# A change to a kernel

A Trainium2 kernel in raw Bass. Each change is traced through the code before it is run; then its result is given, and at the end why.

## The inputs

The reference program's inputs, by name, type and shape:

~~~text
x: float32 [32, 256, 128]
L0_tok_filt: float32 [8, 128]
L0_tok_W_k: float32 [1024, 64]
L0_tok_b_k: float32 [64]
L0_attn_Wq: float32 [64, 64]
L0_attn_bq: float32 [64]
L0_attn_Wk: float32 [64, 64]
L0_attn_bk: float32 [64]
L0_attn_Wv: float32 [64, 64]
L0_attn_bv: float32 [64]
L0_attn_Wo: float32 [64, 64]
L0_attn_bo: float32 [64]
L0_ffn_Wg: float32 [64, 8]
L0_ffn_bg: float32 [8]
L0_ffn_bias: float32 [8]
L0_ffn_W1: float32 [8, 64, 128]
L0_ffn_b1: float32 [8, 128]
L0_ffn_W2: float32 [8, 128, 64]
L0_ffn_b2: float32 [8, 64]
~~~

## The kernel

This version passes the check below.

~~~python
from contextlib import ExitStack
import numpy as np
import concourse.bass as bass
from concourse import mybir
F32 = mybir.dt.float32
F32R = mybir.dt.float32r
U32 = mybir.dt.uint32
ALU = mybir.AluOpType
ACT = mybir.ActivationFunctionType
AX = mybir.AxisListType
SEQS, LEN, DIN = 32, 256, 128
TAPS, D = 8, 64
WIN = LEN - TAPS
HALF = WIN // 2
PAIR = 2
GROUPS = SEQS // PAIR
TOK = PAIR * WIN
EXPERTS, HID = 8, 128
EPAIRS = EXPERTS // 2
CHUNKS = 2 * PAIR
VCOLS = PAIR * D + 4
EPS = 1e-5
EXP_LN_SET = 6
KSCALE = D ** -0.5
HTAPS = TAPS // 2
SPAN = WIN + HTAPS
C_BTOK, C_BQ, C_BK, C_BO, C_B1, C_B2, C_FILT, C_BV = 0, 1, 2, 3, 4, 12, 16, 24
NCOLS = 25
R_BG, R_BIAS, R_QK0, R_IOTA = 0, 32, 64, 68
NROWS = 100
K_ID, K_CENTER, K_MEAN, K_FOLD = 0, 128, 256, 384
NCONST = K_FOLD + D
def audio_tower(nc, xt, wtok, cols, const, wqk, wv, wot, rows, bdg, w1, w2, out, weights_dram):
    ctx = ExitStack()
    with ctx:
        def sb(name, shape, dt=F32):
            return ctx.enter_context(nc.sbuf_tensor(name, shape, dt))
        def bank(name):
            return ctx.enter_context(nc.psum_tensor(name, [128, 512], F32))
        def sem(name):
            return ctx.enter_context(nc.semaphore(name))
        wtok_sb = sb("wtok_sb", [128, TAPS, D])
        wconv = sb("wconv", [128, HTAPS, 2, D])
        wconv_hi = sb("wconv_hi", [128, HTAPS, 2 * D], F32R)
        wconv_lo = sb("wconv_lo", [128, HTAPS, 2 * D], F32R)
        col = sb("col", [128, NCOLS])
        row = sb("row", [128, NROWS])
        cst = sb("cst", [128, NCONST])
        bqk = sb("bqk", [128, 1])
        eps = sb("eps", [128, 1])
        warm = sb("warm", [128, 128])
        wqk_sb = sb("wqk_sb", [128, 2 * D])
        wqk_s = sb("wqk_s", [128, 2 * D])
        wqk_hi = sb("wqk_hi", [128, 2 * D], F32R)
        wqk_lo = sb("wqk_lo", [128, 2 * D], F32R)
        wv_sb = sb("wv_sb", [D, D])
        wot_sb = sb("wot_sb", [D, D])
        bv_wide = sb("bv_wide", [D, 128])
        wval = sb("wval", [128, VCOLS])
        bval = sb("bval", [128, VCOLS])
        wg_sb = sb("wg_sb", [128, 2 * EXPERTS])
        w1_sb = sb("w1_sb", [128, EXPERTS, HID])
        w1_hi = sb("w1_hi", [128, EXPERTS, HID], F32R)
        w1_lo = sb("w1_lo", [128, EXPERTS, HID], F32R)
        w2_sb = sb("w2_sb", [HID, EXPERTS, D])
        ident = cst[:, K_ID:K_ID + 128]
        center = cst[:, K_CENTER:K_CENTER + 128]
        meanof = cst[:, K_MEAN:K_MEAN + 128]
        fold = cst[:, K_FOLD:K_FOLD + D]
        x_sb = [sb(f"x{i}", [128, PAIR, LEN]) for i in range(2)]
        x_hi = sb("x_hi", [128, PAIR, LEN], F32R)
        x_lo = sb("x_lo", [128, PAIR, LEN], F32R)
        late = sb("late", [D, PAIR, WIN])
        hsum = sb("hsum", [128, WIN])
        h = [sb(f"h{i}", [128, WIN]) for i in range(2)]
        h2 = [sb(f"h2_{i}", [128, WIN]) for i in range(3)]
        sq = [sb(f"sq{i}", [128, WIN]) for i in range(2)]
        lnv = [sb(f"lnv{i}", [128, WIN]) for i in range(2)]
        rstd = [sb(f"rstd{i}", [128, WIN]) for i in range(2)]
        xn = sb("xn", [128, WIN])
        xn2 = sb("xn2", [128, WIN])
        ts = sb("ts", [128, TOK], F32R)
        xs = [sb(f"xs{i}", [128, TOK], F32R) for i in range(2)]
        qs = sb("qs", [128, TOK], F32R)
        kk = sb("kk", [128, 2, TOK], F32R)
        v_sb = sb("v_sb", [128, 2, VCOLS])
        kmask = sb("kmask", [128, 2, PAIR])
        mask = sb("mask", [128, 2, PAIR])
        nmax = sb("nmax", [128, PAIR, 2])
        psum_p = sb("psum_p", [128, PAIR, 2])
        rsum = sb("rsum", [128, PAIR, 2])
        rmask = sb("rmask", [128, PAIR, 2])
        p_sb = [sb(f"p{b}", [128, 2, WIN]) for b in range(PAIR)]
        pt_sb = [sb(f"pt{b}", [128, 2, WIN]) for b in range(PAIR)]
        lg = sb("lg", [128, CHUNKS, EXPERTS])
        top = sb("top", [128, CHUNKS, 8])
        topi = sb("topi", [128, CHUNKS, 8], U32)
        gbias = sb("gbias", [128, CHUNKS * EXPERTS])
        topf = sb("topf", [128, CHUNKS, 2])
        dlt = sb("dlt", [128, CHUNKS])
        eg = sb("eg", [128, CHUNKS])
        den = sb("den", [128, CHUNKS])
        gw1 = sb("gw1", [128, CHUNKS])
        gw2 = sb("gw2", [128, CHUNKS])
        oh1 = sb("oh1", [128, CHUNKS, EXPERTS])
        oh2 = sb("oh2", [128, CHUNKS, EXPERTS])
        cw1 = sb("cw1", [128, CHUNKS, EXPERTS])
        cw2 = sb("cw2", [128, CHUNKS, EXPERTS])
        cw = sb("cw", [128, EXPERTS, CHUNKS])
        ct_sb = sb("ct_sb", [CHUNKS * EXPERTS, HALF])
        cb = sb("cb", [128, EPAIRS, TOK])
        hid = [sb(f"hid{i}", [128, TOK]) for i in range(4)]
        acc = [sb(f"acc{i}", [128, TOK]) for i in range(2)]
        total = sb("total", [128, TOK])
        bank_h = [bank("bank_h0"), bank("bank_h1")]
        bank_y = [bank("bank_y0"), bank("bank_y1")]
        bank_s = [bank("bank_s0"), bank("bank_s1")]
        bank_a = bank("bank_a")
        bank_b = bank("bank_b")
        par_conv = sem("par_conv")
        par_const = sem("par_const")
        par_attn = sem("par_attn")
        par_moe = sem("par_moe")
        warm_ready = sem("warm_ready")
        set_pool = sem("set_pool")
        set_conv = sem("set_conv")
        set_dve = sem("set_dve")
        set_pe = sem("set_pe")
        passed = sem("passed")
        x_in = [sem("x_in0"), sem("x_in1")]
        o_out = [sem("o_out0"), sem("o_out1"), sem("o_out2")]
        xh_ready = sem("xh_ready")
        xl_ready = sem("xl_ready")
        conv_done = sem("conv_done")
        late_ready = sem("late_ready")
        hsum_ready = sem("hsum_ready")
        h_ready = sem("h_ready")
        cen = [sem("cen1"), sem("cen2")]
        sqr = [sem("sqr1"), sem("sqr2")]
        var = [sem("var1"), sem("var2")]
        lnd = [sem("lnd1"), sem("lnd2")]
        rsd = [sem("rsd1"), sem("rsd2")]
        xn_ready = sem("xn_ready")
        xn2_ready = sem("xn2_ready")
        thi = sem("thi")
        tlo = sem("tlo")
        xhi = sem("xhi")
        xlo = sem("xlo")
        qk_done = sem("qk_done")
        qkh_ready = sem("qkh_ready")
        qkl_ready = sem("qkl_ready")
        k_copied = sem("k_copied")
        v_done = sem("v_done")
        v_ready = sem("v_ready")
        kmask_ready = sem("kmask_ready")
        mask_ready = sem("mask_ready")
        sc_done = sem("sc_done")
        nmax_ready = sem("nmax_ready")
        ex_ready = sem("ex_ready")
        rs_ready = sem("rs_ready")
        rm_ready = sem("rm_ready")
        p_ready = sem("p_ready")
        pt_done = sem("pt_done")
        pt_ready = sem("pt_ready")
        pv_done = sem("pv_done")
        h2_ready = sem("h2_ready")
        gate_done = sem("gate_done")
        topk = sem("topk")
        dlt_ready = sem("dlt_ready")
        eg_ready = sem("eg_ready")
        ct_done = sem("ct_done")
        ct_ready = sem("ct_ready")
        cb_in = [sem("cb_in0"), sem("cb_in1")]
        ct_stored = sem("ct_stored")
        l1_done = sem("l1_done")
        hid_ready = [sem("hid_even"), sem("hid_odd")]
        y_done = sem("y_done")
        acc_ready = sem("acc_ready")
        sum_ready = sem("sum_ready")
        fin_done = sem("fin_done")
        out_ready = sem("out_ready")
        WARMUP = 12
        N_CONV, N_ATTN, N_MOE = 2, 5, 4
        TOPK = 10
        def after(eng, s, value):
            if value > 0:
                eng.wait_ge(s, value)
        def hold(eng, s, value):
            eng.wait_ge(s, value)
            eng.sem_inc(passed, 1)
        def after_hold(eng, s, value):
            if value > 0:
                hold(eng, s, value)
        def live(g):
            return 0 <= g < GROUPS
        def run(iteration):
            for t in range(-1, GROUPS + 4):
                iteration(t)
        def low_parts(eng, dst, src):
            eng.tensor_tensor(dst[D:128, 0:WIN], src[0:D, :], dst[0:D, 0:WIN].bitcast(F32), ALU.subtract)
            return eng.tensor_tensor(dst[0:D, WIN:TOK], src[D:128, :], dst[D:128, WIN:TOK].bitcast(F32),
                                     ALU.subtract)
        def add(eng, m, p):
            eng.wait_ge(acc_ready, 4 * m + p + 1)
            if p == 1:
                after(eng, fin_done, m)
                eng.tensor_tensor(total[:, :], acc[0][:, :], acc[1][:, :], ALU.add).then_inc(sum_ready, 1)
            else:
                eng.wait_ge(sum_ready, 3 * m + p - 1)
                eng.tensor_tensor(total[:, :], total[:, :], acc[p % 2][:, :], ALU.add).then_inc(sum_ready, 1)
        block = ctx.enter_context(nc.Block())
        @block.sync
        def _(sp):
            sp.dma_start(wtok_sb[:, :, :], wtok).then_inc(par_conv, 16)
            sp.dma_start(cst[:, :], const).then_inc(par_const, 16)
            for dst, src in ((wqk_sb[0:D, :], wqk), (wqk_sb[D:128, :], wqk), (wv_sb[:, :], wv), (wot_sb[:, :], wot),
                             (row[:, :], rows)):
                sp.dma_start(dst, src).then_inc(par_attn, 16)
            for dst, src in ((w1_sb[0:D, :, :], w1), (w1_sb[D:128, :, :], w1), (w2_sb[:, :, :], w2),
                             (wg_sb[:, :], bdg)):
                sp.dma_start(dst, src).then_inc(par_moe, 16)
            def store_weights(m):
                hold(sp, ct_ready, m + 1)
                for half in range(2):
                    after_hold(sp, cb_in[half], 32 * m)
                sp.dma_start(weights_dram.rearrange("e (j t) -> (e j) t", j=CHUNKS),
                             ct_sb[:, :]).then_inc(ct_stored, 16)
            def spread(m, half):
                if half == 0:
                    hold(sp, ct_stored, 16 * m + 16)
                    after_hold(sp, acc_ready, 4 * m)
                for s in range(2):
                    src = weights_dram.rearrange("(p s) t -> s p t", s=2)[s:s + 1, 2 * half:2 * half + 2, :]
                    sp.dma_start(cb[s * D:s * D + D, 2 * half:2 * half + 2, :],
                                 src.to_broadcast([D, 2, TOK])).then_inc(cb_in[half], 16)
            def load(d):
                after_hold(sp, xh_ready, d - 1)
                after_hold(sp, xl_ready, d - 1)
                sp.dma_start(x_sb[d % 2][:, :, :], xt[d]).then_inc(x_in[d % 2], 16)
            def copy_keys(n):
                hold(sp, qkl_ready, 2 * n + 2)
                sp.dma_start(kk[0:D, :, :].bitcast(F32), kk[D:128, :, :].bitcast(F32)).then_inc(k_copied, 16)
            def store(f):
                hold(sp, out_ready, f + 1)
                sp.dma_start(out[f], h2[f % 3][:, :]).then_inc(o_out[f % 3], 16)
            def iteration(t):
                c, m, f = t - 1, t - 3, t - 4
                if live(f):
                    spread(f, 1)
                if live(t + 1):
                    if t + 1 > 0:
                        load(t + 1)
                if live(m):
                    store_weights(m)
                    spread(m, 0)
                if live(f):
                    store(f)
                if live(c):
                    copy_keys(c)
            run(iteration)
            for i in range(3):
                sp.wait_ge(o_out[i], 16 * len(range(i, GROUPS, 3)))
        @block.gpsimd
        def _(pool):
            pool.memset(eps[:, :], EPS).then_inc(set_pool, 1)
            def scale(n, b):
                pool.wait_ge(rm_ready, 2 * n + b + 1)
                pool.tensor_tensor(p_sb[b][0:HALF, :, :], p_sb[b][0:HALF, :, :],
                                   rmask[0:HALF, b, :].unsqueeze(2).to_broadcast([HALF, 2, WIN]),
                                   ALU.mult).then_inc(p_ready, 1)
            def low_inputs(d):
                pool.wait_ge(xh_ready, d + 1)
                pool.tensor_tensor(x_lo[:, :, :], x_sb[d % 2][:, :, :], x_hi[:, :, :].bitcast(F32),
                                   ALU.subtract).then_inc(xl_ready, 1)
            def iteration(t):
                n, f = t - 2, t - 4
                if live(f):
                    add(pool, f, 1)
                if live(n):
                    scale(n, 0)
                    scale(n, 1)
                if live(f):
                    add(pool, f, 2)
                if live(t + 1):
                    low_inputs(t + 1)
            run(iteration)
        @block.scalar
        def _(act):
            act.add_instruction(mybir.InstLoadActFuncSet(
                name=nc.get_next_instruction_name(), engine=mybir.EngineType.Activation, ins=[], outs=[],
                act_func_set_id=EXP_LN_SET))
            act.dma_start(col[:, :], cols).then_inc(par_conv, 16)
            act.dma_start(x_sb[0][:, :, :], xt[0]).then_inc(x_in[0], 16)
            def exps(n, b):
                act.wait_ge(nmax_ready, 2 * n + b + 1)
                after(act, pt_done, 2 * n + b - 1)
                after(act, rs_ready, 2 * n + b - 1)
                for i in range(2):
                    last = act.activation(p_sb[b][0:HALF, i, :], bank_s[b][0:HALF, i * WIN:(i + 1) * WIN], ACT.Exp,
                                          bias=nmax[0:HALF, b, i:i + 1], accum_out=psum_p[0:HALF, b, i:i + 1])
                last.then_inc(ex_ready, 1)
            def relu(m, e):
                p, s = e // 2, e % 2
                act.wait_ge(l1_done, 8 * m + e + 1)
                after(act, y_done, 4 * m + p - 1)
                act.activation(hid[2 * (p % 2) + s][:, :], bank_h[s][:, 0:TOK], ACT.Relu,
                               bias=col[:, C_B1 + e:C_B1 + e + 1]).then_inc(hid_ready[s], 1)
            def square(g, which, src):
                act.wait_ge(cen[which], g + 1)
                after(act, var[which], g)
                act.activation(sq[which][:, :], src[:, 0:WIN], ACT.Square).then_inc(sqr[which], 1)
            def log_variance(g, which, src):
                act.wait_ge(var[which], g + 1)
                act.activation(lnv[which][:, :], src[:, WIN:2 * WIN], ACT.Ln, bias=eps[:, :]).then_inc(lnd[which], 1)
            def inverse_deviation(g, which, used):
                act.wait_ge(lnd[which], g + 1)
                after(act, used, g)
                act.activation(rstd[which][:, :], lnv[which][:, :], ACT.Exp, scale=-0.5).then_inc(rsd[which], 1)
            def high_parts(dst, src):
                act.activation(dst[0:D, 0:WIN], src[0:D, :], ACT.Copy)
                return act.activation(dst[D:128, WIN:TOK], src[D:128, :], ACT.Copy)
            def turned(n, b):
                act.wait_ge(pt_done, 2 * n + b + 1)
                after(act, pv_done, n)
                act.activation(pt_sb[b][0:HALF, :, :], bank_s[b][0:HALF, 0:TOK].rearrange("p (a b) -> p a b", a=2),
                               ACT.Copy).then_inc(pt_ready, 1)
            def later_taps(c):
                act.wait_ge(conv_done, c + 1)
                after(act, hsum_ready, c)
                act.activation(late[:, :, :],
                               bank_a[D:128, 0:PAIR * SPAN].rearrange("p (a b) -> p a b", a=PAIR)[:, :, HTAPS:SPAN],
                               ACT.Identity, bias=col[D:128, C_BTOK:C_BTOK + 1]).then_inc(late_ready, 1)
            def high_queries(c):
                act.wait_ge(qk_done, c + 1)
                after(act, sc_done, 2 * c)
                act.activation(qs[0:D, :], bank_b[0:D, 0:TOK], ACT.Identity, bias=bqk[0:D, :])
            def high_keys(c):
                act.activation(kk[D:128, 0, :], bank_b[D:128, 0:TOK], ACT.Identity,
                               bias=bqk[D:128, :]).then_inc(qkh_ready, 1)
            act.wait_ge(par_conv, 16 * N_CONV)
            act.wait_ge(set_pool, 1)
            def high_inputs(d):
                act.wait_ge(x_in[d % 2], 8 * (d - d % 2) + 16)
                after(act, conv_done, d)
                act.activation(x_hi[:, :, :], x_sb[d % 2][:, :, :], ACT.Copy).then_inc(xh_ready, 1)
            def high_tokens(c):
                act.wait_ge(xn_ready, c + 1)
                after(act, qk_done, c)
                high_parts(ts, xn).then_inc(thi, 1)
            def high_tokens_2(n):
                act.wait_ge(xn2_ready, n + 1)
                after(act, l1_done, 8 * (n - 1))
                high_parts(xs[n % 2], xn2).then_inc(xhi, 1)
            def rectify(d):
                act.wait_ge(hsum_ready, d + 1)
                after(act, h2_ready, d - 1)
                act.activation(h[d % 2][:, :], hsum[:, :], ACT.Relu).then_inc(h_ready, 1)
            def gate_exp(n):
                act.wait_ge(dlt_ready, n + 1)
                act.activation(eg[0:HALF, :], dlt[0:HALF, :], ACT.Exp).then_inc(eg_ready, 1)
            def iteration(t):
                d, c, n, m, f = t, t - 1, t - 2, t - 3, t - 4
                if live(n):
                    exps(n, 0)
                if live(f):
                    relu(f, 7)
                if live(n):
                    exps(n, 1)
                if live(c):
                    high_tokens(c)
                if live(d):
                    later_taps(d)
                if live(m):
                    relu(m, 0)
                    relu(m, 1)
                if live(n):
                    turned(n, 0)
                    turned(n, 1)
                if live(d + 1):
                    high_inputs(d + 1)
                if live(m):
                    relu(m, 2)
                if live(c):
                    high_queries(c)
                if live(m):
                    relu(m, 3)
                if live(c):
                    high_keys(c)
                if live(n):
                    square(n, 1, bank_s[0])
                if live(m):
                    relu(m, 4)
                if live(d):
                    rectify(d)
                if live(n):
                    log_variance(n, 1, bank_s[0])
                    inverse_deviation(n, 1, xn2_ready)
                if live(d):
                    square(d, 0, bank_b)
                if live(m):
                    relu(m, 5)
                    relu(m, 6)
                if live(n):
                    high_tokens_2(n)
                if live(d):
                    log_variance(d, 0, bank_b)
                if live(n):
                    gate_exp(n)
                if live(d):
                    inverse_deviation(d, 0, xn_ready)
            run(iteration)
        @block.vector
        def _(dve):
            dve.memset(warm[:, :], 0.0).then_inc(warm_ready, 1)
            dve.wait_ge(par_conv, 16 * N_CONV)
            dve.tensor_tensor(wconv[:, :, :, :], wtok_sb[:, :, :].rearrange("p (s f) k -> p f s k", s=2),
                              col[:, C_FILT:C_FILT + TAPS].rearrange("p (s f) -> p f s", s=2).unsqueeze(3)
                              .to_broadcast([128, HTAPS, 2, D]), ALU.mult).then_inc(set_conv, 1)
            dve.wait_ge(set_conv, 1)
            wide_w = wconv[:, :, :, :].rearrange("p f s k -> p f (s k)")
            dve.tensor_copy(wconv_hi[:, :, :], wide_w).then_inc(set_conv, 1)
            dve.wait_ge(set_conv, 2)
            dve.tensor_tensor(wconv_lo[:, :, :], wide_w, wconv_hi[:, :, :].bitcast(F32),
                              ALU.subtract).then_inc(set_conv, 1)
            def attention_parameters():
                dve.wait_ge(par_attn, 16 * N_ATTN)
                dve.tensor_copy(bqk[0:D, :], col[0:D, C_BQ:C_BQ + 1])
                dve.tensor_scalar(bqk[D:128, :], col[D:128, C_BK:C_BK + 1], KSCALE, None, ALU.mult)
                dve.tensor_copy(bv_wide[:, :], col[0:D, C_BV:C_BV + 1].to_broadcast([D, 128]))
                dve.tensor_copy(wqk_s[:, 0:D], wqk_sb[:, 0:D])
                dve.tensor_scalar(wqk_s[:, D:], wqk_sb[:, D:], KSCALE, None, ALU.mult).then_inc(set_dve, 1)
                dve.wait_ge(set_dve, 1)
                dve.tensor_copy(wqk_hi[:, :], wqk_s[:, :])
                dve.memset(wval[:, :], 0.0).then_inc(set_dve, 1)
                dve.wait_ge(set_dve, 2)
                dve.tensor_tensor(wqk_lo[:, :], wqk_s[:, :], wqk_hi[:, :].bitcast(F32), ALU.subtract)
                for j in range(2):
                    rows_j = slice(j * D, j * D + D)
                    dve.tensor_copy(wval[rows_j, 128 + j:129 + j], wqk_sb[rows_j, 0:1])
                    dve.tensor_copy(wval[rows_j, 130 + j:131 + j], wqk_sb[rows_j, D:D + 1])
                dve.tensor_tensor(gbias[:, :], row[:, R_BG:R_BG + 32], row[:, R_BIAS:R_BIAS + 32], ALU.add)
                dve.tensor_copy(bval[:, PAIR * D:VCOLS], row[:, R_QK0:R_QK0 + 4]).then_inc(set_dve, 1)
            def value_weights():
                dve.wait_ge(set_pe, 1)
                for b in range(PAIR):
                    rows_b = slice(b * D, b * D + D)
                    dve.tensor_copy(wval[rows_b, b * D:b * D + D], bank_y[0][rows_b, 0:D])
                    last = dve.tensor_copy(bval[:, b * D:b * D + D], bank_y[0][:, D:2 * D])
                last.then_inc(set_dve, 1)
            def expert_parameters():
                dve.wait_ge(par_moe, 16 * N_MOE)
                dve.tensor_copy(w1_hi[:, :, :], w1_sb[:, :, :]).then_inc(set_dve, 1)
                dve.wait_ge(set_dve, 5)
                dve.tensor_tensor(w1_lo[:, :, :], w1_sb[:, :, :], w1_hi[:, :, :].bitcast(F32),
                                  ALU.subtract).then_inc(set_dve, 1)
            def weigh(m, p):
                dve.wait_ge(y_done, 4 * m + p + 1)
                dve.wait_ge(cb_in[p // 2], 32 * m + 32)
                after(dve, sum_ready, 3 * m + (-1, 0, 1, 1)[p])
                dve.scalar_tensor_tensor(out=acc[p % 2][:, :], in0=bank_y[p % 2][:, 0:TOK],
                                         scalar=col[:, C_B2 + p:C_B2 + p + 1], in1=cb[:, p, :], op0=ALU.add,
                                         op1=ALU.mult).then_inc(acc_ready, 1)
            def rowmax(n, b):
                dve.wait_ge(sc_done, 2 * n + b + 1)
                after(dve, ex_ready, 2 * n + b - 1)
                dve.tensor_reduce(nmax[0:HALF, b, :], bank_s[b][0:HALF, 0:TOK].rearrange("p (a b) -> p a b", a=2),
                                  AX.X, ALU.max, negate=True).then_inc(nmax_ready, 1)
            def recip(n, b):
                dve.wait_ge(ex_ready, 2 * n + b + 1)
                after(dve, p_ready, 2 * n + b - 1)
                dve.reciprocal(rsum[0:HALF, b, :], psum_p[0:HALF, b, :]).then_inc(rs_ready, 1)
                dve.wait_ge(rs_ready, 2 * n + b + 1)
                dve.wait_ge(mask_ready, n + 1)
                dve.tensor_tensor(rmask[0:HALF, b, :], rsum[0:HALF, b, :], mask[0:HALF, :, b],
                                  ALU.mult).then_inc(rm_ready, 1)
            T = slice(0, HALF)
            def by_chunk(a):
                return a.rearrange("p (a b) -> p a b", a=CHUNKS)
            def wide(a):
                return a.unsqueeze(2).to_broadcast([HALF, CHUNKS, EXPERTS])
            def seen(m, k):
                dve.wait_ge(topk, TOPK * m + k)
            def logits(m):
                dve.wait_ge(gate_done, m + 1)
                dve.tensor_tensor(lg[T, :, :].rearrange("p (b i) e -> p i b e", b=PAIR),
                                  bank_s[0][T, 0:CHUNKS * EXPERTS].rearrange("p (i b e) -> p i b e", i=2, b=PAIR),
                                  gbias[T, :].rearrange("p (i b e) -> p i b e", i=2, b=PAIR), ALU.add).then_inc(topk, 1)
            def largest(m):
                hold(dve, topk, TOPK * m + 1)
                for j in range(CHUNKS):
                    last = dve.max(top[T, j, :], lg[T, j, :])
                last.then_inc(topk, 1)
            def difference(m):
                seen(m, 2)
                dve.tensor_tensor(dlt[T, :], top[T, :, 1], top[T, :, 0], ALU.subtract).then_inc(dlt_ready, 1)
            def indices(m):
                seen(m, 2)
                for j in range(CHUNKS):
                    last = dve.max_index(topi[T, j, :], top[T, j, :], lg[T, j, :])
                last.then_inc(topk, 1)
            def denominator(m):
                seen(m, 3)
                dve.tensor_copy(topf[T, :, :], topi[T, :, 0:2]).then_inc(topk, 1)
                dve.wait_ge(eg_ready, m + 1)
                dve.tensor_scalar(den[T, :], eg[T, :], 1.0, None, ALU.add).then_inc(topk, 1)
            def one_hot(m):
                iota = by_chunk(row[T, R_IOTA:R_IOTA + 32])
                seen(m, 5)
                dve.reciprocal(gw1[T, :], den[T, :]).then_inc(topk, 1)
                dve.tensor_tensor(oh1[T, :, :], iota, wide(topf[T, :, 0]), ALU.is_equal)
                dve.tensor_tensor(oh2[T, :, :], iota, wide(topf[T, :, 1]), ALU.is_equal).then_inc(topk, 1)
            def weights(m):
                seen(m, 6)
                dve.tensor_tensor(gw2[T, :], eg[T, :], gw1[T, :], ALU.mult).then_inc(topk, 1)
                seen(m, 7)
                dve.tensor_tensor(cw1[T, :, :], oh1[T, :, :], wide(gw1[T, :]), ALU.mult)
            def second_weight(m):
                seen(m, 8)
                dve.tensor_tensor(cw2[T, :, :], oh2[T, :, :], wide(gw2[T, :]), ALU.mult).then_inc(topk, 1)
            def both_weights(m):
                seen(m, 9)
                after(dve, ct_done, m)
                dve.tensor_tensor(cw[T, :, :].rearrange("p e j -> p j e"), cw1[T, :, :], cw2[T, :, :],
                                  ALU.add).then_inc(topk, 1)
            def both_taps(c):
                dve.wait_ge(late_ready, c + 1)
                after(dve, h_ready, c)
                for b in range(PAIR):
                    last = dve.tensor_tensor(hsum[b * D:b * D + D, :], bank_a[0:D, b * SPAN:b * SPAN + WIN],
                                             late[:, b, :], ALU.add)
                last.then_inc(hsum_ready, 1)
            def keep_weights(m):
                dve.wait_ge(ct_done, m + 1)
                after(dve, ct_stored, 16 * m)
                dve.tensor_copy(ct_sb[:, :], bank_b[0:CHUNKS * EXPERTS, 0:HALF]).then_inc(ct_ready, 1)
            def normalise(c):
                dve.wait_ge(rsd[0], c + 1)
                after(dve, v_done, c)
                after(dve, tlo, c)
                dve.tensor_tensor(xn[:, :], bank_b[:, 0:WIN], rstd[0][:, :], ALU.mult).then_inc(xn_ready, 1)
            def normalise_2(n):
                dve.wait_ge(rsd[1], n + 1)
                after(dve, gate_done, n)
                after(dve, xlo, n)
                dve.tensor_tensor(xn2[:, :], bank_s[0][:, 0:WIN], rstd[1][:, :], ALU.mult).then_inc(xn2_ready, 1)
            def keep_values(c):
                dve.wait_ge(v_done, c + 1)
                after(dve, pv_done, c)
                dve.tensor_tensor(v_sb[0:HALF, :, :],
                                  bank_s[1][0:HALF, 0:2 * VCOLS].rearrange("p (a b) -> p a b", a=2),
                                  bval[0:HALF, :].unsqueeze(1).to_broadcast([HALF, 2, VCOLS]),
                                  ALU.add).then_inc(v_ready, 1)
            def low_queries(c):
                dve.wait_ge(qkh_ready, c + 1)
                dve.scalar_tensor_tensor(out=qs[D:128, :], in0=bank_b[0:D, 0:TOK], scalar=bqk[0:D, :],
                                         in1=qs[0:D, :].bitcast(F32), op0=ALU.add,
                                         op1=ALU.subtract).then_inc(qkl_ready, 1)
            def low_keys(c):
                dve.wait_ge(qkh_ready, c + 1)
                dve.scalar_tensor_tensor(out=kk[D:128, 1, :], in0=bank_b[D:128, 0:TOK], scalar=bqk[D:128, :],
                                         in1=kk[D:128, 0, :].bitcast(F32), op0=ALU.add,
                                         op1=ALU.subtract).then_inc(qkl_ready, 1)
            def masks(c):
                dve.wait_ge(v_ready, c + 1)
                dve.tensor_scalar(kmask[0:HALF, :, :], v_sb[0:HALF, :, 130:132], 0.0, None,
                                  ALU.not_equal).then_inc(kmask_ready, 1)
                dve.wait_ge(kmask_ready, c + 1)
                dve.scalar_tensor_tensor(out=mask[0:HALF, :, :], in0=v_sb[0:HALF, :, 128:130], scalar=0.0,
                                         in1=kmask[0:HALF, :, :], op0=ALU.not_equal,
                                         op1=ALU.mult).then_inc(mask_ready, 1)
            def low_tokens(c):
                dve.wait_ge(thi, c + 1)
                low_parts(dve, ts, xn).then_inc(tlo, 1)
            def low_tokens_2(n):
                dve.wait_ge(xhi, n + 1)
                low_parts(dve, xs[n % 2], xn2).then_inc(xlo, 1)
            def residual(n):
                dve.wait_ge(pv_done, n + 1)
                after(dve, o_out[n % 3], 16 * (n // 3))
                dve.scalar_tensor_tensor(out=h2[n % 3][:, :], in0=bank_s[0][:, 0:WIN], scalar=col[:, C_BO:C_BO + 1],
                                         in1=h[n % 2][:, :], op0=ALU.add, op1=ALU.add).then_inc(h2_ready, 1)
            def final(f):
                dve.wait_ge(fin_done, f + 1)
                dve.tensor_tensor(h2[f % 3][:, :], bank_s[1][:, 0:WIN], h2[f % 3][:, :], ALU.add).then_inc(out_ready, 1)
            def iteration(t):
                d, c, n, m, f = t, t - 1, t - 2, t - 3, t - 4
                if live(c):
                    normalise(c)
                if live(m):
                    one_hot(m)
                if live(n):
                    rowmax(n, 1)
                if live(m):
                    weights(m)
                    second_weight(m)
                if live(n):
                    recip(n, 0)
                if live(m):
                    both_weights(m)
                    low_tokens_2(m)
                if live(n):
                    recip(n, 1)
                if live(m):
                    keep_weights(m)
                if live(f):
                    weigh(f, 2)
                    weigh(f, 3)
                if live(c):
                    low_tokens(c)
                    if c == 0:
                        value_weights()
                if live(f):
                    add(dve, f, 3)
                    final(f)
                if live(d):
                    both_taps(d)
                    if d == 0:
                        attention_parameters()
                if live(n):
                    residual(n)
                if live(c):
                    low_queries(c)
                    low_keys(c)
                    if c == 0:
                        expert_parameters()
                if live(m):
                    weigh(m, 0)
                if live(c):
                    keep_values(c)
                    masks(c)
                if live(n):
                    normalise_2(n)
                if live(m):
                    weigh(m, 1)
                if live(n):
                    logits(n)
                    largest(n)
                    difference(n)
                    indices(n)
                if live(c):
                    rowmax(c, 0)
                if live(n):
                    denominator(n)
            run(iteration)
        @block.tensor
        def _(pe):
            def bounded(groups):
                return min(groups, GROUPS)
            def conv(c, steps):
                passes = [(w, x, j) for w, x in ((wconv_hi, x_hi), (wconv_lo, x_hi), (wconv_hi, x_lo))
                          for j in range(HTAPS)]
                for k in steps:
                    w, x, j = passes[k]
                    if k == 0:
                        pe.wait_ge(xh_ready, c + 1)
                        after(pe, hsum_ready, c)
                    if c == 0 and k == HTAPS:
                        pe.wait_ge(set_conv, 3)
                    if k == 2 * HTAPS:
                        pe.wait_ge(xl_ready, c + 1)
                    last = pe.matmul(bank_a[:, 0:PAIR * SPAN].rearrange("p (a b) -> p a b", a=PAIR), w[:, j, :],
                                     x[:, :, j:j + SPAN], start=(k == 0), stop=(k == len(passes) - 1))
                if len(passes) - 1 in steps:
                    last.then_inc(conv_done, 1)
            def scores(n, b):
                pe.wait_ge(k_copied, 16 * n + 16)
                pe.wait_ge(qkl_ready, 2 * n + 2)
                if b == 0:
                    after(pe, topk, TOPK * (n - 1) + 1)
                else:
                    pe.wait_ge(v_ready, n + 1)
                for i in range(2):
                    for part in range(2):
                        last = pe.matmul(bank_s[b][0:HALF, i * WIN:(i + 1) * WIN],
                                         qs[:, b * WIN + i * HALF:b * WIN + (i + 1) * HALF],
                                         kk[:, part, b * WIN:(b + 1) * WIN], start=(part == 0), stop=(part == 1))
                last.then_inc(sc_done, 1)
            def turn_p(n, b):
                pe.wait_ge(p_ready, 2 * n + b + 1)
                for j in range(2):
                    for i in range(2):
                        at = j * WIN + i * HALF
                        last = pe.transpose(bank_s[b][0:HALF, at:at + HALF],
                                            p_sb[b][0:HALF, i, j * HALF:(j + 1) * HALF], ident[0:HALF, 0:HALF])
                last.then_inc(pt_done, 1)
            def turn_weights(m):
                pe.wait_ge(topk, TOPK * m + TOPK)
                pe.wait_ge(xn_ready, bounded(m + 3))
                if m + 2 >= GROUPS:
                    pe.wait_ge(qkl_ready, 2 * GROUPS)
                after(pe, ct_ready, m)
                pe.transpose(bank_b[0:CHUNKS * EXPERTS, 0:HALF], cw[0:HALF, :, :].rearrange("p e j -> p (e j)"),
                             ident[0:HALF, 0:HALF]).then_inc(ct_done, 1)
            def hidden(m, e):
                if e == 0:
                    pe.wait_ge(xhi, m + 1)
                    pe.wait_ge(xlo, m + 1)
                after(pe, hid_ready[e % 2], 4 * m + e // 2)
                pe.matmul(bank_h[e % 2][:, 0:TOK], w1_hi[:, e, :], xs[m % 2][:, :], start=True, stop=False)
                pe.matmul(bank_h[e % 2][:, 0:TOK], w1_lo[:, e, :], xs[m % 2][:, :], start=False,
                          stop=True).then_inc(l1_done, 1)
            def expert_out(m, p):
                pe.wait_ge(hid_ready[0], 4 * m + p + 1)
                pe.wait_ge(hid_ready[1], 4 * m + p + 1)
                after(pe, acc_ready, 4 * m + p - 1)
                for s in range(2):
                    last = pe.matmul(bank_y[p % 2][s * D:s * D + D, 0:TOK], w2_sb[:, 2 * p + s, :],
                                     hid[2 * (p % 2) + s][:, :], start=True, stop=True)
                last.then_inc(y_done, 1)
            def centre(g, which, dst, src):
                pe.matmul(dst[:, 0:WIN], center, src[:, :], start=True, stop=True).then_inc(cen[which], 1)
            def variance(g, which, dst):
                pe.wait_ge(sqr[which], g + 1)
                pe.matmul(dst[:, WIN:2 * WIN], meanof, sq[which][:, :], start=True, stop=True).then_inc(var[which], 1)
            def parameter_products():
                pe.wait_ge(par_attn, 16 * N_ATTN)
                pe.wait_ge(set_dve, 3)
                for b in range(PAIR):
                    pe.matmul(bank_y[0][b * D:b * D + D, 0:D], wv_sb[:, :], wot_sb[:, :], start=True, stop=True)
                pe.matmul(bank_y[0][:, D:2 * D], bv_wide[:, :], wot_sb[:, :], start=True, stop=True).then_inc(set_pe, 1)
            pe.wait_ge(warm_ready, 1)
            for _ in range(WARMUP):
                pe.matmul(bank_h[0][:, 0:128], warm[:, :], warm[:, :], start=True, stop=True)
            pe.wait_ge(set_conv, 2)
            def fold_halves(f):
                pe.wait_ge(sum_ready, 3 * f + 3)
                pe.wait_ge(pt_ready, 2 * bounded(f + 3))
                if f + 2 >= GROUPS:
                    pe.wait_ge(out_ready, f)
                for b in range(PAIR):
                    last = pe.matmul(bank_s[1][b * D:b * D + D, 0:WIN], fold, total[:, b * WIN:(b + 1) * WIN],
                                     start=True, stop=True)
                last.then_inc(fin_done, 1)
            def first_centre(c):
                if c == 0:
                    pe.wait_ge(par_const, 16)
                pe.wait_ge(h_ready, c + 1)
                after(pe, qkl_ready, 2 * c)
                centre(c, 0, bank_b, h[c % 2])
            def attend(n):
                pe.wait_ge(pt_ready, 2 * n + 2)
                for j in range(2):
                    for b in range(PAIR):
                        last = pe.matmul(bank_s[0][b * D:b * D + D, 0:WIN], v_sb[0:HALF, j, b * D:b * D + D],
                                         pt_sb[b][0:HALF, j, :], start=(j == 0), stop=(j == 1))
                last.then_inc(pv_done, 1)
            def queries_keys(c):
                pe.wait_ge(thi, c + 1)
                pe.wait_ge(tlo, c + 1)
                after(pe, ct_ready, c - 1)
                pe.matmul(bank_b[:, 0:TOK], wqk_hi[:, :], ts[:, :], start=True, stop=False)
                pe.matmul(bank_b[:, 0:TOK], wqk_lo[:, :], ts[:, :], start=False, stop=True).then_inc(qk_done, 1)
            def values(c):
                if c == 0:
                    pe.wait_ge(set_dve, 4)
                pe.wait_ge(xn_ready, c + 1)
                after(pe, pt_ready, 2 * c)
                after(pe, out_ready, c - 2)
                for i in range(2):
                    last = pe.matmul(bank_s[1][0:HALF, i * VCOLS:(i + 1) * VCOLS], xn[:, i * HALF:(i + 1) * HALF],
                                     wval[:, :], start=True, stop=True)
                last.then_inc(v_done, 1)
            def gate(m):
                pe.wait_ge(xn2_ready, m + 1)
                if m == 0:
                    pe.wait_ge(par_moe, 16 * N_MOE)
                    pe.wait_ge(set_dve, 6)
                for i in range(2):
                    last = pe.matmul(bank_s[0][0:HALF, i * 16:i * 16 + 16], xn2[:, i * HALF:(i + 1) * HALF],
                                     wg_sb[:, :], start=True, stop=True)
                last.then_inc(gate_done, 1)
            def second_centre(n):
                pe.wait_ge(h2_ready, n + 1)
                centre(n, 1, bank_s[0], h2[n % 3])
            def iteration(t):
                d, c, n, m, f = t, t - 1, t - 2, t - 3, t - 4
                if live(d):
                    conv(d, range(0, 2))
                if live(n):
                    values(n)
                if live(m):
                    variance(m, 1, bank_s[0])
                if live(f):
                    hidden(f, 5)
                if live(c):
                    first_centre(c)
                if live(f):
                    hidden(f, 6)
                if live(d):
                    conv(d, range(2, 4))
                if live(m):
                    gate(m)
                if live(c):
                    variance(c, 0, bank_b)
                if live(d):
                    conv(d, range(4, 6))
                if live(n):
                    scores(n, 0)
                if live(f):
                    hidden(f, 7)
                if live(d):
                    conv(d, range(6, 8))
                if live(n):
                    scores(n, 1)
                if live(d):
                    conv(d, range(8, 12))
                if live(f):
                    expert_out(f, 2)
                    expert_out(f, 3)
                if live(m):
                    turn_weights(m)
                    hidden(m, 0)
                    hidden(m, 1)
                if live(n):
                    turn_p(n, 0)
                    turn_p(n, 1)
                if live(m):
                    hidden(m, 2)
                    hidden(m, 3)
                if live(c):
                    if c == 0:
                        parameter_products()
                    queries_keys(c)
                if live(f):
                    fold_halves(f)
                if live(n):
                    attend(n)
                if live(m):
                    expert_out(m, 0)
                    expert_out(m, 1)
                    hidden(m, 4)
                if live(n):
                    second_centre(n)
            run(iteration)
def constants():
    half = np.arange(128) // D
    same = (half[:, None] == half[None, :]).astype(np.float32)
    eye = np.eye(128, dtype=np.float32)
    return np.concatenate([eye, eye - same / D, same / D, np.tile(np.eye(D, dtype=np.float32), (2, 1))],
                          axis=1).astype(np.float32)
NAMES = ("x", "L0_tok_filt", "L0_tok_W_k", "L0_tok_b_k", "L0_attn_Wq", "L0_attn_bq", "L0_attn_Wk", "L0_attn_bk",
         "L0_attn_Wv", "L0_attn_bv", "L0_attn_Wo", "L0_attn_bo", "L0_ffn_Wg", "L0_ffn_bg", "L0_ffn_bias",
         "L0_ffn_W1", "L0_ffn_b1", "L0_ffn_W2", "L0_ffn_b2")
def kernel(x, L0_tok_filt, L0_tok_W_k, L0_tok_b_k, L0_attn_Wq, L0_attn_bq, L0_attn_Wk, L0_attn_bk, L0_attn_Wv,
           L0_attn_bv, L0_attn_Wo, L0_attn_bo, L0_ffn_Wg, L0_ffn_bg, L0_ffn_bias, L0_ffn_W1, L0_ffn_b1, L0_ffn_W2,
           L0_ffn_b2):
    import concourse.bacc as bacc
    from concourse.bass_utils import run_bass_kernel_spmd
    a = {k: np.asarray(v) for k, v in zip(NAMES, (
        x, L0_tok_filt, L0_tok_W_k, L0_tok_b_k, L0_attn_Wq, L0_attn_bq, L0_attn_Wk, L0_attn_bk, L0_attn_Wv,
        L0_attn_bv, L0_attn_Wo, L0_attn_bo, L0_ffn_Wg, L0_ffn_bg, L0_ffn_bias, L0_ffn_W1, L0_ffn_b1, L0_ffn_W2,
        L0_ffn_b2))}
    def diagonal(w):
        out = np.zeros((2 * D, 2 * w.shape[1]), w.dtype)
        out[0:D, 0:w.shape[1]] = w
        out[D:, w.shape[1]:] = w
        return out
    def twice(v):
        return np.concatenate([v, v]).reshape(128, 1)
    cols = np.concatenate([
        twice(a["L0_tok_b_k"]), twice(a["L0_attn_bq"]), twice(a["L0_attn_bk"]), twice(a["L0_attn_bo"]),
        a["L0_ffn_b1"].T, a["L0_ffn_b2"].reshape(EPAIRS, 128).T, a["L0_tok_filt"].T, twice(a["L0_attn_bv"])], axis=1)
    qk0 = [a["L0_attn_bq"][0:1]] * 2 + [a["L0_attn_bk"][0:1]] * 2
    rows = np.concatenate([a["L0_ffn_bg"]] * CHUNKS + [a["L0_ffn_bias"]] * CHUNKS + qk0
                          + [np.arange(EXPERTS, dtype=np.float32)] * CHUNKS)
    arrays = {
        "xt": a["x"].reshape(GROUPS, PAIR, LEN, DIN).transpose(0, 3, 1, 2),
        "wtok": a["L0_tok_W_k"].reshape(TAPS, DIN, D).transpose(1, 0, 2),
        "cols": cols,
        "const": constants(),
        "wqk": np.concatenate([a["L0_attn_Wq"].T, a["L0_attn_Wk"].T], axis=1),
        "wv": a["L0_attn_Wv"],
        "wot": a["L0_attn_Wo"].T,
        "rows": np.tile(rows, (128, 1)),
        "bdg": diagonal(a["L0_ffn_Wg"]),
        "w1": a["L0_ffn_W1"].transpose(1, 0, 2),
        "w2": a["L0_ffn_W2"].transpose(1, 0, 2),
    }
    arrays = {k: np.ascontiguousarray(v) for k, v in arrays.items()}
    nc = bacc.Bacc("TRN2", target_bir_lowering=False, num_devices=1)
    aps = [nc.dram_tensor(k, v.shape, F32, kind="ExternalInput").ap() for k, v in arrays.items()]
    out = nc.dram_tensor("out", [GROUPS, 128, WIN], F32, kind="ExternalOutput").ap()
    weights_dram = nc.dram_tensor("weights", [EXPERTS, TOK], F32).ap()
    audio_tower(nc, *aps, out, weights_dram)
    r = run_bass_kernel_spmd(nc, [arrays], core_ids=[0])
    return r.results[0]["out"].reshape(SEQS, D, WIN).transpose(0, 2, 1)
~~~

## The check

Each version is built for the chip and then run in the instruction-level simulator with its race detector on. The run must end, and the outputs must be finite and agree with the reference within bounds. A version can fail by a data race, a semaphore race, a deadlock, NaN or inf, wrong values, a read of memory that it has not written, or a refusal by the build. The simulator fills memory that was never written with NaN and refuses most reads of bytes that still belong to an earlier tile.

## Change 1, to the kernel above

~~~diff
--- before.py
+++ after.py
@@ -268,14 +268,27 @@
                 pool.tensor_tensor(p_sb[b][0:HALF, :, :], p_sb[b][0:HALF, :, :],
                                    rmask[0:HALF, b, :].unsqueeze(2).to_broadcast([HALF, 2, WIN]),
                                    ALU.mult).then_inc(p_ready, 1)
+            def low_tokens_2(n):
+                pool.wait_ge(xhi, n + 1)
+                pool.wait_ge(xl_ready, min(n + 4, GROUPS))
+                after(pool, sum_ready, 3 * n - 2)
+                dst, src = xs[n % 2], xn2
+                pool.tensor_tensor(dst[D:128, 0:WIN], src[0:D, :], dst[0:D, 0:WIN].bitcast(F32),
+                                   ALU.subtract).then_inc(xlo, 1)
+                pool.wait_ge(xlo, 2 * n + 1)
+                pool.tensor_tensor(dst[0:D, WIN:TOK], src[D:128, :], dst[D:128, WIN:TOK].bitcast(F32),
+                                   ALU.subtract).then_inc(xlo, 1)
+                pool.wait_ge(xlo, 2 * n + 2)
             def low_inputs(d):
                 pool.wait_ge(xh_ready, d + 1)
                 pool.tensor_tensor(x_lo[:, :, :], x_sb[d % 2][:, :, :], x_hi[:, :, :].bitcast(F32),
                                    ALU.subtract).then_inc(xl_ready, 1)
             def iteration(t):
-                n, f = t - 2, t - 4
+                n, m, f = t - 2, t - 3, t - 4
                 if live(f):
                     add(pool, f, 1)
+                if live(m):
+                    low_tokens_2(m)
                 if live(n):
                     scale(n, 0)
                     scale(n, 1)
@@ -541,7 +554,7 @@
             def normalise_2(n):
                 dve.wait_ge(rsd[1], n + 1)
                 after(dve, gate_done, n)
-                after(dve, xlo, n)
+                after(dve, xlo, 2 * n)
                 dve.tensor_tensor(xn2[:, :], bank_s[0][:, 0:WIN], rstd[1][:, :], ALU.mult).then_inc(xn2_ready, 1)
             def keep_values(c):
                 dve.wait_ge(v_done, c + 1)
@@ -571,9 +584,6 @@
             def low_tokens(c):
                 dve.wait_ge(thi, c + 1)
                 low_parts(dve, ts, xn).then_inc(tlo, 1)
-            def low_tokens_2(n):
-                dve.wait_ge(xhi, n + 1)
-                low_parts(dve, xs[n % 2], xn2).then_inc(xlo, 1)
             def residual(n):
                 dve.wait_ge(pv_done, n + 1)
                 after(dve, o_out[n % 3], 16 * (n // 3))
@@ -597,7 +607,6 @@
                     recip(n, 0)
                 if live(m):
                     both_weights(m)
-                    low_tokens_2(m)
                 if live(n):
                     recip(n, 1)
                 if live(m):
@@ -694,7 +703,7 @@
             def hidden(m, e):
                 if e == 0:
                     pe.wait_ge(xhi, m + 1)
-                    pe.wait_ge(xlo, m + 1)
+                    pe.wait_ge(xlo, 2 * m + 2)
                 after(pe, hid_ready[e % 2], 4 * m + e // 2)
                 pe.matmul(bank_h[e % 2][:, 0:TOK], w1_hi[:, e, :], xs[m % 2][:, :], start=True, stop=False)
                 pe.matmul(bank_h[e % 2][:, 0:TOK], w1_lo[:, e, :], xs[m % 2][:, :], start=False,
~~~

### Trace

1. The hunks in order.
   - Pool gains `low_tokens_2`. It waits on `xhi`, `xl_ready`, `sum_ready` and its own `xlo`, and makes two subtractions from `xn2` into `xs[n % 2]`, each raising `xlo` by 1.
   - Pool's `iteration` defines `m = t - 3` and calls it between `add(pool, f, 1)` and `scale(n, 0)`.
   - DVE `normalise_2` waits `xlo` at `2 * n` instead of `n`.
   - DVE loses the function, and its call after `both_weights(m)`.
   - PE `hidden` waits `xlo` at `2 * m + 2`.

2. Counts of `xlo`. Group 0 gives 1 and 2, group 1 gives 3 and 4, group 7 gives 15 and 16. Pool waits `2 * n + 1` after its first subtraction and `2 * n + 2` after the second. PE waits 2, 4, ..., 32. DVE before writing `xn2` of group n waits 2n: skipped for n=0, 2 for n=1, 8 for n=4, 14 for n=7. Each consumer therefore needs both halves. Only Pool increments `xlo`, and each increment is confirmed by Pool before the next, so no other increment can meet a wait. The counts agree.

3. Does `pool.wait_ge(xl_ready, min(n + 4, GROUPS))` wait for Pool's own future? The run starts at t=-1 with `low_inputs(0)`. The call for m=0 is at t=3 and asks for 4; `low_inputs(0)` to `low_inputs(3)` were issued in iterations -1 to 2, so 4 is reachable. At t=6, m=3 asks 7 and inputs 0 to 6 are issued. At t=18, m=15 asks 16, the final total. No self-deadlock.

4. `after(pool, sum_ready, 3 * n - 2)`: for m=0 the value is -2 and is skipped. For m=1 at t=4, f=0, it asks 1, which is the increment of `add(pool, 0, 1)` just issued. For m=7, f=6, it asks 19 = 3*6+1, again Pool's own. Can the DVE increment `3f` reorder with it? `add` for p=1 waits `fin_done` at f, and `fold_halves(f-1)` waited `sum_ready` at 3f, so the earlier three are in. The wait has one possible meaning.

5. Could the new place of the work close a cycle? In Pool iteration t, `add(pool, f, 1)` needs `acc_ready` 4f+2, from `weigh(m, 1)` in DVE iteration t-1, and `fin_done` f, from `fold_halves(f-1)` in PE iteration t-1. `low_tokens_2(m)` needs `xhi` m+1, from ACT `high_tokens_2` in iteration t-1. Nothing of iteration t on another engine is needed. The consumers are `hidden(m, 0)` on PE in iteration t and `normalise_2(n)` on DVE in iteration t, with 2n = 2(m+1). Both lie after the producers. `scale(n, 0)` now follows, and `low_tokens_2` depends on nothing that waits for `p_ready` of that iteration. At t=3 there is no live f, and `xhi` ≥ 1 comes from t=2. At t=10 the same holds with f=6. No cycle.

6. Operands. In both subtractions the two inputs start on the same partition (0 and 0, then 64 and 64) and the output starts on the other half. All are in SBUF, so the ban on GpSimd with PSUM is not touched. `xs` is F32R written from F32 inputs, the same types as Pool's `x_lo` write. Is a shifted output allowed on GpSimd? The Trainium skill, GPSIMD Engine Reference, says each core works on its native 16 partitions and that consecutive Pool instructions are no barrier between cores; it states no ban on an output starting elsewhere. This stays a residual doubt. What it does make acute is the order between Pool instructions across partitions.

7. That order: are earlier Pool instructions finished before the first subtraction? For t=3 the last Pool instruction before is `low_inputs(3)`, whose `xl_ready` 4 is awaited. For t=4 to 18 the last is `add(pool, f, 1)`, whose `sum_ready` is awaited, and each core takes its instructions in order, so `scale` and `add(.., 2)` before it are finished as well. Between the halves `xlo` 2n+1 is awaited, and after them 2n+2 precedes `scale`. No shifted access overlaps another Pool instruction.

8. Data of `xs`. ACT writes `dst[0:D, 0:WIN]` and `dst[D:128, WIN:TOK]`, then raises `xhi`; Pool waits for it and reads exactly those, writing the other two quarters. PE reads all 128 rows after `xhi` and `xlo`. Reuse: group n=2 rewrites `xs[0]` after `l1_done` ≥ 8, all of group 0's `hidden`; Pool's write follows by `xhi`. Group 7 waits 48, groups 0 to 5. Closed. All four quarters are written before the first matmul.

9. Data of `xn2`. DVE writes it; ACT waits `xn2_ready`, and Pool reads after `xhi`, so the write is ordered. The next write on DVE waits `gate_done` and `xlo` 2n, which covers Pool's two reads, and ACT's reads precede `xhi`. This is the new cross-engine reuse, and `after(dve, xlo, 2 * n)` closes it.

10. Waits that left DVE: `dve.wait_ge(xhi, n + 1)`. Did a later DVE access lean on it? `denominator(m)`, one iteration earlier, waits `eg_ready` m+1, and ACT issues `gate_exp` after `high_tokens_2` of the same group, so that progress is already known through a FIFO engine. The neighbours are now `both_weights(m)` and `recip(n, 1)`: the latter reads `psum_p`, `mask` and `rsum`, none written by the former, and waits on `ex_ready`, `rs_ready` and `mask_ready`. No stale read appears.

11. What PE learned from a DVE `xlo`: that `both_weights(m)` had passed. `turn_weights(m)` directly before `hidden(m, 0)` waits `topk` at 10m+10, the increment of `both_weights(m)`, so PE keeps that knowledge. Bank writes in `hidden` still hang on `hid_ready`. Pool only gained waits, so its other accesses lose nothing.

12. Weighing. Counts, waits, reuse of `xs` and `xn2`, and order among Pool cores all close. The riskiest access is Pool's read of `xn2` against the next `normalise_2`, closed by `after(dve, xlo, 2 * n)`. The only remainder is the half-shifted Pool output, for which no prohibition appears. Arithmetic is the same fp32 subtraction. The forecast is a pass.

Verdict before the run: it passes the check (chance of passing: 86 in 100).

### Result

The version passed the check. It also gave the right result on a Trainium2 chip.

## Why change 1 passed

A near version failed with a data race:

~~~text
RaceCondition: Serialization hazard (Pool instruction with Q7 core 4 writing SBUF partitions 64-79 then Pool instruction with Q7 core 0 writing SBUF partitions 64-79): the earlier instruction is Pool instruction #12 and engine Pool is only synchronized with Pool instructions through #11 when the current instruction issues; two Q7 cores both reading, or both writing, the same 16 SBUF partitions at the same time can corrupt data and hang the Pool engine (seen on trn2 hardware). Make the Pool engine wait for the earlier instruction's completion before it issues the current one.
Earlier instruction:
[cut]
~~~

From that version to this one:

~~~diff
--- before.py
+++ after.py
@@ -271,5 +271,13 @@
             def low_tokens_2(n):
                 pool.wait_ge(xhi, n + 1)
-                low_parts(pool, xs[n % 2], xn2).then_inc(xlo, 1)
+                pool.wait_ge(xl_ready, min(n + 4, GROUPS))
+                after(pool, sum_ready, 3 * n - 2)
+                dst, src = xs[n % 2], xn2
+                pool.tensor_tensor(dst[D:128, 0:WIN], src[0:D, :], dst[0:D, 0:WIN].bitcast(F32),
+                                   ALU.subtract).then_inc(xlo, 1)
+                pool.wait_ge(xlo, 2 * n + 1)
+                pool.tensor_tensor(dst[0:D, WIN:TOK], src[D:128, :], dst[D:128, WIN:TOK].bitcast(F32),
+                                   ALU.subtract).then_inc(xlo, 1)
+                pool.wait_ge(xlo, 2 * n + 2)
             def low_inputs(d):
                 pool.wait_ge(xh_ready, d + 1)
@@ -547,5 +555,5 @@
                 dve.wait_ge(rsd[1], n + 1)
                 after(dve, gate_done, n)
-                after(dve, xlo, n)
+                after(dve, xlo, 2 * n)
                 dve.tensor_tensor(xn2[:, :], bank_s[0][:, 0:WIN], rstd[1][:, :], ALU.mult).then_inc(xn2_ready, 1)
             def keep_values(c):
@@ -696,5 +704,5 @@
                 if e == 0:
                     pe.wait_ge(xhi, m + 1)
-                    pe.wait_ge(xlo, m + 1)
+                    pe.wait_ge(xlo, 2 * m + 2)
                 after(pe, hid_ready[e % 2], 4 * m + e // 2)
                 pe.matmul(bank_h[e % 2][:, 0:TOK], w1_hi[:, e, :], xs[m % 2][:, :], start=True, stop=False)
~~~

The risk lay in moving a half-shifted subtraction to Pool. Counted from each operand's start partition, the output `dst[D:128, 0:WIN]` puts core 0 on partitions 64-79, while in an instruction starting at partition 0, such as `add(pool, f, 1)` or `low_inputs`, core 4 has them. Two cores can then meet on the same 16 partitions unless the earlier instruction has completed.

The message states the rule: Pool must wait for the earlier instruction's completion before it issues the current one. The near version waited only for `xhi`, then issued `low_parts(pool, xs[n % 2], xn2)`, with one increment for both halves. Its message has core 4 writing 64-79 in Pool instruction #12, then core 0 writing 64-79, with Pool synchronized only through #11. Instruction #12 is likely `low_inputs(3)`, just ahead of the first shifted call.

The lines that differ supply the completions. `pool.wait_ge(xl_ready, min(n + 4, GROUPS))` asks 4 at n=0, the increment of `low_inputs(3)`. `after(pool, sum_ready, 3 * n - 2)` asks 1 at n=1, the increment of `add(pool, 0, 1)`. `pool.wait_ge(xlo, 2 * n + 1)` separates the halves, and `pool.wait_ge(xlo, 2 * n + 2)` holds back `scale`. Consumers were recounted to `2 * n` and `2 * m + 2`.

The trace in hindsight. The forecast was right. Step 7 decided it: it ties each new wait for one of Pool's own increments to the instruction it must outlast, though it speaks of order between cores without naming cores 4 and 0 on partitions 64-79.

Step 4 holds: recounted, 1 at m=1 and 19 at m=7 are Pool's own increments, and `fin_done` does hold back the next group's. The counts 2, 16, 8 and 14 in step 2 and 48 in step 8 also hold. 

Step 6 rested on an absence, "it states no ban on an output starting elsewhere"; the passing run settles that a shifted Pool output is accepted, and the chip gave the right result.

To carry over. When work whose input and output start on different partitions moves to Pool, count the cores from each operand's start and check that Pool waits for completion of the preceding Pool instruction, between the shifted instructions, and before the next one.
